# A change to a kernel

A Trainium2 kernel in raw Bass. Each change is traced through the code before it is run; then its result is given, and at the end why.

## The inputs

The reference program's inputs, by name, type and shape:

~~~text
x: float32 [3125, 64]
src: int32 [53125]
dst: int32 [53125]
edge_type_8: int32 [53125]
edge_weight: float32 [53125]
L0_gnn_weight_r: float32 [8, 64, 64]
L1_gnn_W_attn: float32 [64, 128]
L1_gnn_b_attn: float32 [64]
L1_gnn_w_out: float32 [64]
L2_gnn_Wxz: float32 [3, 64, 64]
L2_gnn_bxz: float32 [64]
L2_gnn_Whz: float32 [3, 64, 64]
L2_gnn_bhz: float32 [64]
L2_gnn_Wxr: float32 [3, 64, 64]
L2_gnn_bxr: float32 [64]
L2_gnn_Whr: float32 [3, 64, 64]
L2_gnn_bhr: float32 [64]
L2_gnn_Wxh: float32 [3, 64, 64]
L2_gnn_bxh: float32 [64]
L2_gnn_Whh: float32 [3, 64, 64]
L2_gnn_bhh: float32 [64]
L3_gnn_weight: float32 [64, 64]
L3_gnn_bias: float32 [64]
~~~

## The kernel

This version passes the check below. Parts that the changes do not touch are left out, as marked.

~~~python
from contextlib import ExitStack
import concourse.bass as bass
from concourse import mybir
from concourse.alu_op_type import AluOpType as ALU
F32, I32, BF16, I16 = mybir.dt.float32, mybir.dt.int32, mybir.dt.bfloat16, mybir.dt.int16
ACT = mybir.ActivationFunctionType
AX = mybir.AxisListType
PE_ENGINE = mybir.EngineType.PE
def gnn_kernel(nc, ins, out):
    P = 128
    N, D = ins["x"].shape
    E = ins["src"].shape[0]
    R = ins["L0_gnn_weight_r"].shape[0]
# ... lines 14 to 18 left out
    IT = T // (2 * H)
    assert IT * 2 * H == T and N < NB * P
# ... lines 21 to 24 left out
    BANK = 512
# ... lines 26 to 46 left out
    REGIONS = {"first": (0, FIRST), "mid": (FIRST, FIRST), "high": (MID, FIRST), "last": (3 * FIRST, LAST + 1)}
# ... lines 48 to 62 left out
    ORDER = (("first", "mid", "high", "last"), ("last", "high", "mid", "first"))
# ... lines 64 to 66 left out
    BANKS_OF = {"mid": (0, 1), "high": (2, 3), "first": (4, 5), "last": (6,)}
# ... lines 68 to 73 left out
    EXT_UP = (REGIONS["last"][0] - HIGH) * P
# ... lines 75 to 78 left out
    with ctx:
# ... lines 80 to 151 left out
        col_fine = sb("col_fine", [P, 2 * IT])
# ... lines 153 to 282 left out
        acc = ps("acc", [P, 8 * BANK])
# ... lines 284 to 323 left out
        passes = ["rel", "att"]
# ... lines 325 to 327 left out
        FREED = 2 * IT + 2
        sum_passes = ["rel", "agg"]
        slot_free = {k: sem(f"slot_free_{k}") for k in [*sum_passes, "att"]}
        onehot_ready = {k: sem(f"onehot_ready_{k}") for k in [*sum_passes, "att"]}
# ... lines 332 to 368 left out
        local_here = [sem(f"local_here{h}") for h in range(2)]
# ... lines 370 to 383 left out
        row_picked = sem("row_picked")
        row_turned = sem("row_turned")
        row_taken = sem("row_taken")
        row_made = sem("row_made")
        row_put = sem("row_put")
# ... lines 389 to 419 left out
        def bank_summed(engine, k, i):
            if k == 1 and i in (1, 5):
                engine.wait_ge(slot_done, used_by(1, "mid" if i == 1 else "first"))
            elif k == 1:
# ... lines 424 to 436 left out
        EXT_STAGES = ("high", "last", "last", "high")
        EXT_BLOCKS = {"high": (1, 2), "last": (0, 3)}
# ... lines 439 to 442 left out
        PASS_LOADS = [(k, part, groups) for k in range(2) for part in ORDER[k] if (k, part) != (1, "last")
                      for groups in (PAIRS_OF_GROUPS if part == "last" else SINGLE_GROUPS)]
        KEPT = PASS_SLOTS - len(PAIRS_OF_GROUPS)
        assert len(PASS_LOADS) == 2 * PASS_SLOTS - len(PAIRS_OF_GROUPS) and len(PAIRS_OF_GROUPS) < SLOTS
        def loads_of(k, part):
            return [n for n, load in enumerate(PASS_LOADS) if load[1] == part and (load[0] == k or part == "last")]
        def freed_at(n):
            return n + 1 if n < KEPT else n + 1 + len(PAIRS_OF_GROUPS)
        def used_by(k, part):
            return k * PASS_SLOTS + sum(len(PAIRS_OF_GROUPS if p == "last" else SINGLE_GROUPS)
# ... lines 453 to 455 left out
        LAST_SLOTS = [(g, part) for g in range(NG) for part in ("mid", "first", "high", "last")]
# ... lines 457 to 471 left out
        def _(sp):
            def broadcast_local(key, here):
                with sp.Fori(0, IT) as it:
                    for h in range(2):
                        sp.wait_ge(slot_free[key], it * 2 + h + 1)
# ... lines 477 to 498 left out
            def load_pass(k, reached):
                for part in ORDER[k]:
                    if (k, part) == (1, "last"):
# ... lines 502 to 590 left out
            with sp.Fori(0, ZERO_STEPS) as it:
# ... lines 592 to 594 left out
            for it in range(ZERO_STEPS, IT):
# ... lines 596 to 599 left out
            sp.dma_start(blocks_of(attention_rows), stage[:, :, :]).then_inc(table_stored["att"], 16)
            sp.wait_ge(local_stored, 16)
            sp.wait_ge(lanes_stored, 16)
            broadcast_local("att", local_here)
            sp.wait_ge(slot_free["agg"], FREED)
            sp.wait_ge(needed_ready, 1)
            load_pass(0, {"first": sp.value_load(needed[0:1, 0:1], min_val=16 * FED, max_val=16 * T // 2),
                          "mid": sp.value_load(needed[0:1, 1:2], min_val=16 * FED, max_val=16 * T // 2),
                          "high": sp.value_load(needed[0:1, 2:3], min_val=16 * FED, max_val=16 * T // 2),
                          "last": 16 * T // 2})
# ... lines 610 to 620 left out
        def _(pool):
            last = TC - 1
            pool.memset(raw_dst[:, last, :], 1 << 14).then_inc(raw_cleared, 1)
            pool.memset(raw_src[:, last, :], NODES - 1).then_inc(raw_cleared, 1)
            pool.memset(raw_type[:, last, :], 0).then_inc(raw_cleared, 1)
            pool.memset(raw_weight[:, last, :], 0.0).then_inc(raw_cleared, 1)
# ... lines 627 to 650 left out
            def gather(key, table, ring, width, stores, shares, tiles):
                pool.wait_ge(table_stored[key], 16 * stores)
                with pool.Fori(0, IT) as it:
                    for h in range(2):
                        pool.wait_ge(idx_copied[key], it * 2 + h + 1)
                        for u in range(tiles):
                            if u % (H // shares) == 0:
                                pool.wait_ge(rows_free[key], it * (2 * shares) + (h * shares + u * shares // H + 1))
# ... lines 659 to 662 left out
                            ).then_inc(gathered[key][h], 16)
# ... lines 664 to 667 left out
            def scatter_step(it, first=False, last=False):
                for h in range(2):
                    pool.wait_ge(fed, it * 4 + 2 * h + 2)
                    pool.nop(nofuse=True)
                    for u in range(FED):
                        pool.indirect_dma_start(pairs_by_src, bass.IndirectOffsetOnAxis(ap=fed_idx[:, h, u:u + 1], axis=0),
                                                fed_val[:, h, u:u + 1], None).then_inc(scattered[h], 16)
                        if u == FED // 2:
# ... lines 676 to 679 left out
                            elif not last:
                                pool.wait_ge(scattered[0], it * (16 * FED) + 16 * FED)
                                feed(it + 1, 0)
            def scatter(first, end):
# ... lines 684 to 688 left out
                with pool.Fori(a + 1, b - 1) as it:
                    scatter_step(it)
                scatter_step(b - 1, last=True)
# ... lines 692 to 697 left out
            gather("att", attention_rows, rows2, 2 * D, 1, 1, FETCHED)
# ... lines 699 to 706 left out
        def _(act):
# ... lines 708 to 719 left out
            def feed_relations():
                for h in range(2):
                    copy_indices(idx_rel, 0, h, idx_copied["rel"])
                with act.Fori(0, IT - 1) as it:
# ... lines 724 to 726 left out
            def copy_rows():
                with act.Fori(0, IT) as it:
# ... lines 729 to 732 left out
            def take_sums(key):
                act.wait_ge(slot_free[key], FREED)
# ... lines 735 to 737 left out
            def take_ext(e):
                by_block = ext_t.rearrange("p (j q c) -> p q j c", q=QUADS, c=32)
                if EXT_STAGES[e] == "high":
                    act.wait_ge(slot_done, used_by(e // 2, "high"))
                    for q, i in enumerate(BANKS_OF["high"]):
                        act.activation(by_block[:, 2 * q:2 * q + 2, 1:3], banks[i].rearrange("p (q b c) -> p q b c", q=2, c=32)
                                       [:, :, UPPER:UPPER + 2], ACT.Copy).then_inc(ext_t_ready, 2)
                else:
                    act.wait_ge(slot_done, used_by(e // 2, "last"))
                    for i, j in enumerate(EXT_BLOCKS["last"]):
                        act.activation(by_block[:, :, j], banks[MAIN].rearrange("p (q b c) -> p q b c", q=QUADS, c=32)
                                       [:, :, LAST - 1 + i], ACT.Copy).then_inc(ext_t_ready, 2)
            def take_extra(kind, half):
                for g in range(NG):
                    w = len(blocks_in(g)) * P
                    act.wait_ge(extra_done, extra_at(kind, g))
                    act.activation(h_stack[half * D:(half + 1) * D, g * GT * P:g * GT * P + w],
                                   work[3][half * D:(half + 1) * D, 0:w], ACT.Copy).then_inc(extra_taken, 1)
            def take_banks(k, places):
                for i in (EVACUATED[k][at] for at in places):
                    bank_summed(act, k, i)
                    act.activation(nodes_of(i), bank_cells(i), ACT.Copy).then_inc(bank_by_act, 1)
            def gates(part):
                bs = NODE_PARTS[part]
                act.wait_ge(mm_taken[2], GROUPS_DONE[part])
                act.activation(stage[:, bs, 0:D], stage[:, bs, 0:D], ACT.Sigmoid, scale=-1.0).then_inc(gates_done, 1)
                act.activation(stage[:, bs, D:2 * D], stage[:, bs, D:2 * D], ACT.Tanh).then_inc(gates_done, 1)
            def store_support(part):
                bs = NODE_PARTS[part]
                act.wait_ge(mm_taken[3], GROUPS_DONE[part])
                act.dma_start(blocks_of(support_rows)[:, bs, :], support[:, bs, :]).then_inc(table_stored["gcn"], 16)
            std(0)
            for g in range(-(-PAIRED // GT)):
                w = min(GT, PAIRED - g * GT) * P
                act.wait_ge(pair_turned, g + 1)
                act.activation(hT_pair[:, g * GT * P:g * GT * P + w], work[g % 2][:, 0:w], ACT.Copy).then_inc(pair_taken, 1)
            for b in range(NB):
                act.wait_ge(mm_done[0], b + 1)
                act.activation(relation_stage[:, b, :], table_banks[b % len(table_banks)], ACT.Copy).then_inc(mm_taken[0], 1)
            act.wait_ge(prep_taken, 1)
            feed_relations()
            take_sums("rel")
            act.wait_ge(var_ready, 2)
            act.activation(stat[3][:, :, :], stat[2][:, :, :], ACT.Sqrt).then_inc(std_ready, 1)
            std(2)
            take_turned(0, hT_att, range(NG), work)
            act.wait_ge(mm_taken[1], NG)
            for h in range(2):
                copy_indices(idx_src, 0, h, idx_copied["att"])
# ... lines 787 to 793 stand in the diff
            def attention_step(it, last):
                for h in range(2):
# ... lines 796 to 802 stand in the diff
                    if not last:
                        act.activation(upper_ring[h][:, :], col_upper[:, bass.ds((it + 1) * (2 * H) + h * H, H)], ACT.Copy
                                       ).then_inc(upper_ready, 1)
                    act.activation(msg[h][:, :, :], msg[h][:, :, :], ACT.Tanh).then_inc(tanh_ready, 1)
                    if h == 0:
# ... lines 808 to 813 stand in the diff
            attention_step(IT - 1, True)
            act.wait_ge(expo_ready, 1)
            act.activation(weight_e[:, :], expo[:, :], ACT.Exp).then_inc(weight_ready, 1)
            act.wait_ge(ones_ready, 3)
            copy_rows()
            take_sums("agg")
            std(3)
            take_extra("h", 0)
            take_ext(0)
            take_ext(1)
            take_banks(0, range(0, MAIN + 1, 2))
            take_ext(2)
            take_extra("tx", 1)
            take_ext(3)
            take_banks(1, (0, 2, 4))
            gates(0)
            std(4, NODE_PARTS[0])
            gates(1)
            std(5, NODE_PARTS[1])
            take_banks(1, (6,))
            take_turned(1, h_stack[0:D], groups_of(0), banks)
            gates(2)
            take_turned(1, h_stack[0:D], groups_of(1), banks)
            std(6, NODE_PARTS[2])
            store_support(0)
            store_support(1)
            take_turned(1, h_stack[0:D], groups_of(2), banks)
            store_support(2)
            def take_rows(g):
                n = len(blocks_in(g))
                act.wait_ge(cells_used, sum(1 for m in LAST_SLOTS if m[0] <= g))
                act.activation(sums_t[:, g * BANK:g * BANK + n * P].rearrange("p (b r s) -> p b r s", b=n, s=QUADS),
                               work[g % 2][:, 0:n * P].rearrange("p (s b r) -> p b r s", b=n, s=QUADS),
                               ACT.Copy).then_inc(rows_out, 1)
            for g in range(NG):
                take_rows(g)
        @block.tensor
        def _(pe):
            def turn(s, src, ready, groups, pair):
                pe.wait_ge(h_ready, ready)
                for g in groups:
                    n = s * NG + (g if s == 0 else GROUP_ORDER.index(g))
                    if n >= 2:
                        pe.wait_ge(turn_taken, n - 1)
                    for b in blocks_in(g):
                        c = (b - g * GT) * P
                        t = pe.transpose(pair[n % 2][0:D, c:c + P], src[:, b, :], ident[:, :])
                    t.then_inc(turned, 1)
            def clear(bank):
                return pe.matmul(bank, zeros[:, 0:P], zeros[:, :], start=True, stop=False, skip_group_check=True)
            def clear_sums(key, wait=None):
                if wait is not None:
                    pe.wait_ge(wait, 2)
                for i in range(MAIN + 1):
                    m = clear(banks[i])
                    if i >= MAIN - 1:
                        m.then_inc(slot_free[key], 1)
            def add_up(key):
                with pe.Fori(0, IT) as it:
                    for h in range(2):
                        _, at = nc.values_load_multi_w_load_instructions(
                            block_at[0:1, bass.ds(it * (2 * H) + h * H, H)], engines=[PE_ENGINE], min_val=0, max_val=NB - 1,
                            skip_runtime_bounds_check_because="a node's block, below NB")
                        pe.wait_ge(onehot_ready[key], it * 2 + h + 1)
                        if key == "rel":
                            pe.wait_ge(gathered[key][h], (it + 1) * (16 * H))
                        else:
                            pe.wait_ge(rows_copied, it * 2 + h + 1)
                        for u in range(H):
                            for w in range(2):
                                m = pe.matmul(node_sums[:, bass.ds(at[u] * P + w * P, P)], rows[h][:, u, :],
                                              onehot[h][:, u, w * P:(w + 1) * P],
                                              start=False, stop=False, skip_group_check=True)
                            if key == "rel":
                                if u % (H // 2) == H // 2 - 1:
                                    m.then_inc(rows_free[key], 1)
                                m = pe.matmul(degree_bank[:, degree_at:degree_at + 3 * NB], onehot_lo[h][:, u, :],
                                              hi_parts[h][:, u, :], start=False, stop=False, skip_group_check=True)
                        if key == "rel":
                            pe.wait_ge(dups_read, it * 2 + h + 2)
                            for u in range(H):
                                m = pe.matmul(dup_bank[:, u * 7:(u + 1) * 7], eq[h][:, u, :],
                                              dup_right[:, bass.ds(it * (2 * H) + (h * H + u), 1), :]
                                              .rearrange("p a c -> p (a c)"), start=True, stop=True, skip_group_check=True)
                        m.then_inc(slot_free[key], 1)
            def turn_nodes(k):
                pe.wait_ge(sums_by_act, (k + 1) * (MAIN // 2 + 1))
                pe.wait_ge(sums_by_dve, (k + 1) * (MAIN // 2))
                for b in range(NB):
                    c = b // PER_BANK * BANK + b % PER_BANK * D1
                    t = pe.matmul(acc[:, c:c + D1], sums_t[0:D1, b * P:(b + 1) * P], ident[0:D1, 0:D1],
# ... lines 905 to 910 stand in the diff
                    for c in range(2):
                        n = min(BANK, (COARSE if c == 0 else NB - COARSE) * D - at)
                        m = pe.matmul(grid[:, at:at + n], onehot_t[h][:, (H + c) * P:(H + c + 1) * P],
                                      nodes[:, c * COARSE * D + at:c * COARSE * D + at + n],
                                      start=(c == 0), stop=(c == 1), skip_group_check=True)
# ... lines 916 to 921 stand in the diff
                          ).then_inc(row_made, 1)
            def look_up(key):
                for h in range(2):
# ... lines 925 to 945 stand in the diff
            def carried_of(j, i):
                first, count, q0 = BANK_NODES[i] if i < MAIN else (HIGH, LAST, 0)
                quads = 2 if i < MAIN else QUADS
                at = first * P + q0 * count * 32
                return carried[j][:, at:at + quads * count * 32].rearrange("p (q b c) -> p q b c", q=quads, c=32)
            column_half = [0]
            def next_half():
                column_half[0] ^= 1
                return column_half[0]
            def add_part(k, part, between, inside=lambda x: None):
                quads = QUADS // len(BANKS_OF[part])
                w = region_width(part)
                for n in loads_of(k, part):
                    pass_here(pe, n)
                    for j, g in enumerate(PASS_LOADS[n][2]):
                        bs = blocks_in(g)
                        at = j * QUADS * GT * w
                        cells = slot_mem[:, n % SLOTS, at:at + QUADS * len(bs) * w].rearrange("p (q b c) -> p q b c", q=QUADS, c=w)
                        for x, i in enumerate(BANKS_OF[part]):
                            for b in bs:
                                m = rows_times(banks[i].rearrange("p (q c) -> p q c", c=w), next_half(), T_rows[:, b, :],
                                               cells[:, x * quads:(x + 1) * quads, b - bs.start, :])
                            if part in ("mid", "first") and k == 1 and g == NG - 1 and x == 0:
                                m.then_inc(sums_done, 1)
                            if x == 0 and len(BANKS_OF[part]) == 2:
                                inside(g)
                    m.then_inc(slot_done, 1)
                    between(g)
            def turn_ext(e):
                pe.wait_ge(ext_t_ready, 4 * (e + 1))
                pe.wait_ge(extra_taken, extra_at("ext", e) - 1)
                for x, j in enumerate(EXT_BLOCKS[EXT_STAGES[e]]):
                    t = pe.matmul(work[3][:, x * D:(x + 1) * D], ext_t[:, j * P:(j + 1) * P], fold_ident[:, :],
                                  start=True, stop=True, skip_group_check=True)
                t.then_inc(extra_done, 1)
            def add_carried(e):
                pe.wait_ge(ext_parts_ready, e + 1)
                pe.wait_ge(carried_ready, 2)
                for i in EVACUATED[e // 2]:
                    to = bank_cells(i)
                    for j in EXT_BLOCKS[EXT_STAGES[e]]:
                        for part in range(3):
                            m = rows_times(to, next_half(), ext_parts[:, j, part * D:(part + 1) * D],
                                           carried_of(j, i))
                    if e == 1 or e == 3 and i in (MAIN, 2, 3):
                        m.then_inc(sums_done, 1)
            def turn_extra(kind, src, half, g):
                if extra_at(kind, g) > 1:
                    pe.wait_ge(extra_taken, extra_at(kind, g) - 1)
# ... lines 995 to 1052 left out
            pe.wait_ge(dups_read, 2 * IT + 2)
# ... lines 1054 to 1063 left out
            look_up("att")
# ... lines 1065 to 1100 left out
            add_part(0, "last", lambda x: None)
# ... lines 1102 to 1149 left out
            add_part(1, "last", lambda x: None)
# ... lines 1151 to 1173 left out
            BLOCK_OF = {"first": [*range(FIRST)], "mid": [*range(FIRST, MID)], "high": [*range(MID, HIGH), NB, NB + 1],
                        "last": [*range(HIGH, NB), NB + 2]}
# ... lines 1176 to 1185 left out
                m.then_inc(cells_used, 1)
            def start_rows(g):
                if g >= 2:
                    pe.wait_ge(rows_out, g - 1)
                clear(work[g % 2])
            def turn_out(g):
                pe.wait_ge(rows_out, g + 1)
                if g >= 2:
                    pe.wait_ge(sums_added, g - 1)
                for b in blocks_in(g):
                    t = pe.matmul(work[2 + g % 2][:, (b - g * GT) * D:(b - g * GT + 1) * D], sums_t[:, b * P:(b + 1) * P],
                                  fold_ident[:, :], start=True, stop=True, skip_group_check=True)
                t.then_inc(rows_turned, 1)
            for i, (g, part) in enumerate(LAST_SLOTS):
                if part == "mid":
                    start_rows(g)
                use_slot(i)
                if part == "first" and g > 0:
                    turn_out(g - 1)
            turn_out(NG - 1)
        @block.vector
        def _(dve):
            steps = [0]
            def then(ins):
                steps[0] += 1
                ins.then_inc(vec, 1)
                dve.wait_ge(vec, steps[0])
            def per_node(a, bs=slice(0, NB)):
                return a[:, bs, :].to_broadcast([P, bs.stop - bs.start, D])
            def layernorm(k, sqrt_no, bs=slice(0, NB)):
                xc, sq = xc_of(bs), sq_of(bs)
                then(dve.tensor_reduce(stat[0][:, bs, :], X[:, bs, :], AX.X, ALU.add))
                then(dve.tensor_single_scalar(stat[1][:, bs, :], stat[0][:, bs, :], 1.0 / D, ALU.mult))
                then(dve.tensor_tensor(xc, X[:, bs, :], per_node(stat[1], bs), ALU.subtract))
                then(dve.tensor_tensor(sq, xc, xc, ALU.mult))
                then(dve.tensor_reduce(stat[0][:, bs, :], sq, AX.X, ALU.add))
                dve.tensor_scalar(stat[2][:, bs, :], stat[0][:, bs, :], 1.0 / D, EPS, ALU.mult, ALU.add).then_inc(var_ready, 1)
                dve.wait_ge(std_ready, sqrt_no)
                then(dve.reciprocal(stat[4][:, bs, :], stat[3][:, bs, :]))
                then(dve.tensor_tensor(sq, xc, per_node(stat[4], bs), ALU.mult))
                dve.tensor_single_scalar(Hn[:, bs, :], sq, 0.0, ALU.max).then_inc(h_ready, 1)
            def onehot_rows(key, here, it, h):
                dve.wait_ge(here[h], (it + 1) * 32)
                dve.wait_ge(slot_free[key], it * 2 + h + 1)
                dve.tensor_scalar(onehot_t[h][:, 0:(H + 1) * P], local_ring[h][:, :], iota_part[:, 0:1], None, ALU.is_equal)
                dve.tensor_scalar(onehot_t[h][:, (H + 1) * P:(H + 2) * P], local_ring[h][:, H * P:(H + 1) * P],
                                  iota_part[:, 1:2], None, ALU.is_equal).then_inc(onehot_ready[key], 1)
                dve.tensor_scalar(fine_hot[:, h, :], iota_row[:, 0:COARSE], col_fine[:, bass.ds(it * 2 + h, 1)], None,
                                  ALU.is_equal).then_inc(fine_ready, 1)
# ... lines 1235 to 1240 stand in the diff
                dve.tensor_reduce(found_row, grid_hot.rearrange("p f d -> p d f"), AX.X, ALU.add).then_inc(row_picked, 1)
            def take_dups(it, h):
                got = dup_bank[:, 0:7 * H].rearrange("p (u k) -> p u k", k=7)
                cols = bass.ds(it * (2 * H) + h * H, H)
                dve.tensor_reduce(dup_val[:, cols], got[:, :, 0:3], AX.X, ALU.add)
                return dve.tensor_tensor(dup_seen[:, cols, :], got[:, :, 3:7],
                                         dup_mask[:, :].unsqueeze(1).to_broadcast([P, H, 4]), ALU.mult)
            def relation_step(it):
                for h in range(2):
                    cols = bass.ds(it * (2 * H) + h * H, H)
                    dve.wait_ge(slot_free["rel"], it * 2 + h + 1)
                    take_dups(it, h)
                    dve.tensor_tensor(onehot_hi[h], iota_bank.unsqueeze(1).to_broadcast([P, H, NB]),
                                      col_hi[:, cols].unsqueeze(2).to_broadcast([P, H, NB]),
                                      ALU.is_equal).then_inc(hi_ready, 1)
                    dve.wait_ge(keys_here[h], (it + 1) * 16)
                    for u in range(H):
                        col = bass.ds(it * (2 * H) + (h * H + u), 1)
                        o = dve.tensor_scalar(eq[h][:, u, :], key_ring[h][:, u * P:(u + 1) * P], col_key[:, col], None,
                                              ALU.is_equal)
                    o.then_inc(keys_read, 1)
                    dve.wait_ge(hi_ready, it * 2 + h + 2)
                    for k in range(3):
                        o = dve.tensor_tensor(hi_parts[h][:, :, k * NB:(k + 1) * NB], onehot_hi[h],
                                              degree_parts[:, cols, k:k + 1].to_broadcast([P, H, NB]), ALU.mult)
                    o.then_inc(dups_read, 1)
                    for u in range(H):
                        col = bass.ds(it * (2 * H) + (h * H + u), 1)
                        dve.tensor_scalar(onehot[h][:, u, :], iota_bf[:, :], col_local[:, col], None, ALU.is_equal)
                        o = dve.tensor_scalar(onehot_lo[h][:, u, :], iota_bf[:, 0:P], col_lo[:, col], None, ALU.is_equal)
                    o.then_inc(onehot_ready["rel"], 1)
            def relation_hots():
                dve.sem_inc(rows_free["rel"], 4)
                dve.sem_inc(keys_read, 2)
                dve.wait_ge(table_stored["rel"], 16 * 5)
                dve.tensor_copy(iota_bank, iota_row[:, 0:NB]).then_inc(hi_ready, 1)
                dve.wait_ge(hi_ready, 1)
                with dve.Fori(0, IT - 1) as it:
                    relation_step(it)
                dve.wait_ge(dups_read, 2 * (IT - 1))
                indices(col_key, idx_by_src, slice(0, EARLY))
                relation_step(IT - 1)
            def weighted_hots():
                with dve.Fori(0, IT) as it:
                    for h in range(2):
                        dve.wait_ge(slot_free["agg"], it * 2 + h + 1)
                        for u in range(H):
                            col = bass.ds(it * (2 * H) + (h * H + u), 1)
                            o = dve.tensor_scalar(onehot[h][:, u, :], iota_bf[:, :], col_local[:, col], weight_e[:, col],
                                                  ALU.is_equal, ALU.mult)
                        o.then_inc(onehot_ready["agg"], 1)
# ... lines 1292 to 1294 left out
            def node_parts(to):
                n = whole_banks // PER_BANK
                got = acc[:, 0:n * BANK].rearrange("p (a x) -> p a x", a=n)[:, :, 0:PER_BANK * D1]
                left = acc[:, n * BANK:n * BANK + (NB - whole_banks) * D1]
                return ((to[:, 0:whole_banks, :].rearrange("p (a j) c -> p a j c", a=n),
                         got.rearrange("p a (j c) -> p a j c", c=D1)),
                        (to[:, whole_banks:NB, :], left.rearrange("p (j c) -> p j c", c=D1)))
            def take_sums(key):
                dve.wait_ge(slot_free[key], FREED)
# ... lines 1304 to 1310 left out
            def divided_sums(key):
                then(dve.reciprocal(stat[4][:, :, :], stat[0 if key == "rel" else 1][:, :, :]))
                for (to, got), (by, _) in zip(node_parts(xc), node_parts(stat[4])):
                    dve.tensor_tensor(to, got[..., 0:D], by.to_broadcast([*to.shape]), ALU.mult
                                      ).then_inc(sums_taken[key], 1)
                dve.wait_ge(sums_taken[key], 2)
# ... lines 1317 to 1322 left out
            def indices(key, out, ts):
                seen_from = dup_seen[:, 2 * H + ts.start:2 * H + ts.stop, :]
                then(dve.tensor_reduce(seen[:, ts], seen_from, AX.X, ALU.add))
                then(dve.tensor_tensor(key_off[:, ts], key[:, ts], dump_at[:, ts], ALU.subtract))
# ... lines 1327 to 1381 left out
            dve.sem_inc(rows_derived, 1)
# ... lines 1383 to 1388 left out
            dve.sem_inc(rows_derived, 1)
# ... lines 1390 to 1410 left out
            then(dve.tensor_scalar(row_width, row_col, float(REGIONS["last"][0] * P),
                                   float(region_width("last") - region_width("first")), ALU.is_ge, ALU.mult))
# ... lines 1413 to 1457 left out
            relation_hots()
            dve.wait_ge(slot_free["rel"], FREED - 1)
            take_dups(IT, 0).then_inc(dups_read, 1)
            dve.wait_ge(slot_free["rel"], FREED)
            take_dups(IT, 1).then_inc(dups_read, 1)
            take_sums("rel")
            dve.wait_ge(dups_read, 2 * IT + 2)
            indices(col_key, idx_by_src, slice(EARLY, T))
            take_counts(0)
            then(dve.tensor_single_scalar(stat[0][:, :, :], count[:, :, :], 1.0, ALU.max))
            then(dve.tensor_single_scalar(stat[1][:, :, :], count[:, :, :], 1.0, ALU.min))
            divided_sums("rel")
            then(dve.tensor_single_scalar(sq[:, :, :], xc[:, :, :], 1.0 - KEEP, ALU.mult))
            then(dve.scalar_tensor_tensor(xc[:, :, :], Hn[:, :, :], KEEP, sq[:, :, :], ALU.mult, ALU.add))
            then(dve.scalar_tensor_tensor(sq[:, :, :], xc[:, :, :], 0.0, Hn[:, :, :], ALU.max, ALU.subtract))
            then(dve.tensor_tensor(xc[:, :, :], sq[:, :, :], per_node(stat[1]), ALU.mult))
            then(dve.tensor_tensor(sq[:, :, :], xc[:, :, :], Hn[:, :, :], ALU.add))
            then(dve.tensor_tensor(X[:, :, :], X[:, :, :], sq[:, :, :], ALU.add))
            then(dve.tensor_reduce(stat[5][:, :, :], degree_bank[:, degree_at:degree_at + 3 * NB].rearrange("p (k b) -> p b k", k=3), AX.X, ALU.add))
            then(dve.tensor_single_scalar(stat[1][:, :, :], stat[5][:, :, :], 0.0, ALU.is_gt))
            then(dve.tensor_tensor(stat[0][:, :, :], stat[5][:, :, :], stat[1][:, :, :], ALU.mult))
            then(dve.tensor_scalar(stat[4][:, :, :], stat[1][:, :, :], -1.0, 1.0, ALU.mult, ALU.add))
            dve.tensor_tensor(stat[2][:, :, :], stat[0][:, :, :], stat[4][:, :, :], ALU.add).then_inc(var_ready, 1)
            dve.wait_ge(std_ready, 2)
            then(dve.reciprocal(stat[0][:, :, :], stat[3][:, :, :]))
            then(dve.tensor_tensor(dis[:, :, :], stat[0][:, :, :], stat[1][:, :, :], ALU.mult))
            then(dve.tensor_single_scalar(neg_dis[:, :, :], dis[:, :, :], -1.0, ALU.mult))
            dve.tensor_tensor(neg_dis2[:, :, :], neg_dis[:, :, :], dis[:, :, :], ALU.mult)
            dve.tensor_single_scalar(twice_neg_dis[:, :, :], neg_dis[:, :, :], 2.0, ALU.mult)
            layernorm(1, 3)
            for g in range(NG):
                bs = slice(g * GT, min((g + 1) * GT, NB))
                n = bs.stop - bs.start
                dve.wait_ge(mm_done[1], g + 1)
                got = work[2 + g % 2][:, 0:n * 2 * D].rearrange("p (b a j) -> p b a j", b=n, a=2)
                dve.tensor_copy(stage[:, bs, 0:D], got[:, :, 0, :])
                dve.tensor_tensor(attend_dst[:, bs, :], got[:, :, 1, :], b_attn[:, :].unsqueeze(1).to_broadcast([P, n, D]),
                                  ALU.add).then_inc(mm_taken[1], 1)
            dve.wait_ge(h_ready, 2)
            dve.tensor_copy(stage[:, :, D:2 * D], Hn[:, :, :]).then_inc(table_staged, 1)
            dve.wait_ge(mm_taken[1], NG)
            dve.wait_ge(lanes_stored, 16)
            dve.memset(edge_rows[:, :, D:D1], 1.0).then_inc(ones_ready, 1)
            then(dve.scalar_tensor_tensor(rest[0][:, 0, :], w_out[:, :], -1.0, w_out[:, :], ALU.mult, ALU.max))
            then(dve.tensor_reduce(above[:, :], rest[0][:, 0, :], AX.X, ALU.add))
            then(dve.tensor_scalar(above[:, :], above[:, :], 1.0 + 2.0 ** -10, 1.0, ALU.mult, ALU.add))
            then(dve.tensor_copy(w_out_bank, w_out[:, :]))
            dve.sem_inc(rows_free["att"], 2)
            dve.sem_inc(bank_read, 2)
# ... lines 1507 to 1519 stand in the diff
                    dve.nop(nofuse=True)
                    dve.copy_predicated(both[:, :, 0], upper_ring[h][:, :].unsqueeze(2).to_broadcast([P, H, D]), both[:, :, 1]
                                        ).then_inc(picked, 1)
                    dve.wait_ge(picked, it * 2 + h + 1)
                    dve.tensor_tensor(msg[h][:, :, :], both[:, :, 0], rows2[h][:, :, 0:D], ALU.add).then_inc(bank_read, 1)
# ... lines 1525 to 1536 stand in the diff
                                      ).then_inc(prod_ready, 1)
# ... lines 1538 to 1546 stand in the diff
            dve.wait_ge(scores_turned, 1)
            dve.tensor_copy(V[:, 0:TC - 1, :], work[0][:, 0:(TC - 1) * P].rearrange("p (c e) -> p c e", c=TC - 1))
            then(dve.tensor_copy(V[0:TL, TC - 1, :], work[0][0:TL, (TC - 1) * P:TC * P]))
            def flat(a):
                return a.rearrange("p c e -> p (c e)")
            def scans():
                dve.tensor_tensor_scan(flat(prefix), same, flat(V), 0.0, ALU.mult, ALU.max)
                return dve.tensor_tensor_scan(flat(suffix)[:, ::-1], same_next[:, ::-1], flat(V)[:, ::-1], 0.0,
                                              ALU.mult, ALU.max)
            scans().then_inc(edge_vals_ready, 1)
            dve.memset(carry_f[0:1, :, :], 0.0)
            then(dve.memset(carry_b[0:1, :, :], 0.0))
            dve.tensor_tensor(carry_f[0:1, 0, 1:T], link[:, 1:T], whole[:, 0:T - 1], ALU.mult)
            dve.tensor_tensor(carry_b[0:1, 0, 0:T - 1], link[:, 1:T], whole[:, 1:T], ALU.mult)
            dve.wait_ge(edge_vals_turned, 1)
            dve.tensor_tensor(carry_f[0:1, 1, 1:T], link[:, 1:T], work[2][0:1, 0:T - 1], ALU.mult)
            then(dve.tensor_tensor(carry_b[0:1, 1, 0:T - 1], link[:, 1:T], work[3][0:1, 1:T], ALU.mult))
            dve.tensor_tensor_scan(carries[:, 0, :], carry_f[0:1, 0, :], carry_f[0:1, 1, :], 0.0, ALU.mult, ALU.max)
            dve.tensor_tensor_scan(carries[:, 1, :][:, ::-1], carry_b[0:1, 0, :][:, ::-1], carry_b[0:1, 1, :][:, ::-1],
                                   0.0, ALU.mult, ALU.max).then_inc(carries_ready, 1)
            dve.wait_ge(carries_turned, 1)
            dve.tensor_copy(carry_cols[:, :, 0:TC - 1], work[1][:, 0:2 * TC].rearrange("p (i c) -> p i c", i=2)[:, :, 0:TC - 1])
            then(dve.tensor_copy(carry_cols[0:TL, :, TC - 1:TC],
                                 work[1][0:TL, 0:2 * TC].rearrange("p (i c) -> p i c", i=2)[:, :, TC - 1:TC]))
            for i, e in enumerate((0, P - 1)):
                for rows_, cs in ((P, slice(0, TC - 1)), (TL, slice(TC - 1, TC))):
                    then(dve.tensor_tensor(V[0:rows_, cs, e], V[0:rows_, cs, e], carry_cols[0:rows_, i, cs], ALU.max))
            then(scans())
            dve.tensor_tensor(flat(prefix), flat(prefix), flat(suffix), ALU.max).then_inc(max_ready, 1)
            dve.wait_ge(max_turned, 1)
            then(dve.tensor_scalar(shift, work[3][:, 0:T], above[:, 0:1], None, ALU.subtract))
            dve.tensor_tensor(expo, score[:, :], shift, ALU.subtract).then_inc(expo_ready, 1)
            dve.wait_ge(weight_ready, 1)
            weighted_hots()
            take_sums("agg")
            take_counts(1)
            then(dve.tensor_single_scalar(stat[0][:, :, :], count[:, :, :], 0.0, ALU.is_equal))
            then(dve.tensor_tensor(stat[1][:, :, :], stat[0][:, :, :], count[:, :, :], ALU.add))
            divided_sums("agg")
            then(dve.tensor_tensor(X[:, :, :], X[:, :, :], xc, ALU.add))
            layernorm(2, 4)
            dve.wait_ge(h_ready, 3)
            dve.tensor_tensor(T_rows, Hn[:, :, :], per_node(dis), ALU.mult).then_inc(rows_scaled, 1)
            then(dve.tensor_tensor(bias_cheb[:, :, :], b_cheb[:, 0, :, :], b_cheb[:, 1, :, :], ALU.add))
            then(dve.tensor_tensor(w_stack[0:D, :, :], w_stack[0:D, :, :], w_last[0:D, :, :], ALU.subtract))
            carry_nodes()
            split_ext(0)
            split_ext(1)
            take_banks(0, range(1, MAIN + 1, 2))
# ... lines 1596 to 1665 left out
            for i, (g, part) in enumerate(LAST_SLOTS):
                turn_slot(i)
                if part == "last" and g >= 2:
# ... lines 1669 to 1688 left out
~~~

## The check

Each version is built for the chip and then run in the instruction-level simulator with its race detector on. The run must end, and the outputs must be finite and agree with the reference within bounds. A version can fail by a data race, a semaphore race, a deadlock, NaN or inf, wrong values, a read of memory that it has not written, or a refusal by the build. The simulator fills memory that was never written with NaN and refuses most reads of bytes that still belong to an earlier tile.

## Change 1, to the kernel above

~~~diff
--- before.py
+++ after.py
@@ -787,7 +787,7 @@
                 act.activation(upper_ring[h][:, :], col_upper[:, h * H:(h + 1) * H], ACT.Copy).then_inc(upper_ready, 1)
             act.wait_ge(idx_ready, 2)
             def take_row(it, h):
-                act.wait_ge(row_turned, it * 2 + h + 1)
+                act.wait_ge(row_turned, it * 2 + h + 2)
                 act.activation(found_row_t[0:D, :], row_t_bank, ACT.Copy).then_inc(row_taken, 1)
                 act.wait_ge(row_made, it * 2 + h + 1)
                 act.activation(rows2[h][:, FETCHED, :], row_bank, ACT.Copy).then_inc(row_put, 1)
@@ -796,7 +796,7 @@
                     act.wait_ge(gathered["att"][h], (it + 1) * (16 * FETCHED))
                     if not last:
                         copy_indices(idx_src, it + 1, h, idx_copied["att"])
-                    act.wait_ge(row_put, it * 2 + h + 1)
+                    act.wait_ge(row_put, it * 2 + h + 2)
                     act.activation(edge_rows[:, bass.ds(it * (2 * H) + h * H, H), 0:D], rows2[h][:, :, D:2 * D],
                                    ACT.Copy).then_inc(rows_kept, 1)
                     act.wait_ge(bank_read, it * 2 + h + 3)
@@ -808,6 +808,7 @@
                         take_row(it, 1)
                     elif not last:
                         take_row(it + 1, 0)
+            act.sem_inc(row_put, 1)
             take_row(0, 0)
             with act.Fori(0, IT - 1) as it:
                 attention_step(it, False)
@@ -905,6 +906,7 @@
                                   start=True, stop=True, skip_group_check=True)
                 t.then_inc(nodes_turned, 1)
             def fetch(it, h):
+                pe.wait_ge(onehot_ready["att"], it * 2 + h + 1)
                 pe.wait_ge(grid_read, it * 2 + h + 1)
                 nodes = Hn[:, :, :].rearrange("p b d -> p (b d)")
                 for at in range(0, COARSE * D, BANK):
@@ -916,6 +918,7 @@
                 m.then_inc(grid_done, 1)
             def turn_row(it, h):
                 pe.wait_ge(row_picked, it * 2 + h + 1)
+                pe.wait_ge(row_put, it * 2 + h + 1)
                 pe.matmul(row_t_bank, found_row, ident[:, :], start=True, stop=True, skip_group_check=True).then_inc(row_turned, 1)
                 pe.wait_ge(row_taken, it * 2 + h + 1)
                 pe.matmul(row_bank, found_row_t[0:D, :], w_beside[0:D, :], start=True, stop=True, skip_group_check=True
@@ -925,21 +928,27 @@
                     for i in range(2):
                         m = pe.matmul(found[h][:, i * BANK:(i + 1) * BANK], zeros[:, 0:P], zeros[:, :], start=True, stop=True)
                     m.then_inc(slot_free[key], 1)
-                with pe.Fori(0, IT) as it:
+                def look_step(it, last):
                     for h in range(2):
                         _, at = nc.values_load_multi_w_load_instructions(
                             block_at[0:1, bass.ds(it * (2 * H) + h * H, H)], engines=[PE_ENGINE],
                             min_val=0, max_val=NB - 1,
                             skip_runtime_bounds_check_because="a node's block, below NB")
-                        pe.wait_ge(onehot_ready[key], it * 2 + h + 1)
-                        fetch(it, h)
                         pe.wait_ge(bank_read, it * 2 + h + 1)
                         for u in range(H):
                             there = attend_dst[:, :, :].rearrange("p b c -> p (b c)")[:, bass.ds(at[u] * D, 2 * D)]
                             m = pe.matmul(found[h][:, u * 2 * D:(u + 1) * 2 * D], onehot_t[h][:, u * P:(u + 1) * P], there,
                                           start=True, stop=True, skip_group_check=True)
                         m.then_inc(slot_free[key], 1)
+                        if h == 0:
+                            fetch(it, 1)
+                        elif not last:
+                            fetch(it + 1, 0)
                         turn_row(it, h)
+                fetch(0, 0)
+                with pe.Fori(0, IT - 1) as it:
+                    look_step(it, False)
+                look_step(IT - 1, True)
             def rows_times(out, half, rows_, cells):
                 return pe.matmul(out[half * D:(half + 1) * D], rows_, cells, start=False, stop=False,
                                  skip_group_check=True)
@@ -1235,6 +1244,7 @@
             def pick_row(it, h):
                 dve.wait_ge(fine_ready, it * 2 + h + 1)
                 dve.wait_ge(grid_done, it * 2 + h + 1)
+                dve.wait_ge(row_turned, it * 2 + h + 1)
                 dve.tensor_tensor(grid_hot, grid.rearrange("p (f d) -> p f d", d=D),
                                   fine_hot[:, h, :].unsqueeze(2).to_broadcast([P, COARSE, D]), ALU.mult).then_inc(grid_read, 1)
                 dve.wait_ge(grid_read, it * 2 + h + 2)
@@ -1507,13 +1517,19 @@
             dve.wait_ge(table_stored["att"], 16)
             dve.tensor_copy(w_beside[0:D, 0:D], w_attn_t[:, 0, :])
             dve.tensor_copy(w_beside[0:D, D:2 * D], ident[0:D, 0:D]).then_inc(grid_read, 1)
+            dve.sem_inc(row_turned, 1)
             for h in range(2):
                 onehot_rows("att", local_here, 0, h)
             pick_row(0, 0)
-            def score_step(it, last):
+            onehot_rows("att", local_here, 1, 0)
+            def score_step(it, left):
                 for h in range(2):
+                    if h == 0:
+                        pick_row(it, 1)
+                    elif left > 0:
+                        pick_row(it + 1, 0)
                     dve.wait_ge(gathered["att"][h], (it + 1) * (16 * FETCHED))
-                    dve.wait_ge(row_put, it * 2 + h + 1)
+                    dve.wait_ge(row_put, it * 2 + h + 2)
                     dve.wait_ge(slot_free["att"], it * 2 + h + 3)
                     dve.wait_ge(upper_ready, it * 2 + h + 1)
                     both = found[h].rearrange("p (t w d) -> p t w d", t=H, w=2)
@@ -1525,12 +1541,8 @@
                     dve.wait_ge(bank_read, it * 2 + h + 3)
                     dve.wait_ge(rows_kept, it * 2 + h + 1)
                     dve.sem_inc(rows_free["att"], 1)
-                    if not last:
-                        onehot_rows("att", local_here, it + 1, h)
-                    if h == 0:
-                        pick_row(it, 1)
-                    elif not last:
-                        pick_row(it + 1, 0)
+                    if left > h:
+                        onehot_rows("att", local_here, it + 1 + h, 1 - h)
                     dve.wait_ge(tanh_ready, it * 2 + h + 1)
                     dve.tensor_tensor(rest[h][:, :, :], msg[h][:, :, :],
                                       w_out_bank.unsqueeze(1).to_broadcast([P, H, D]), ALU.mult
@@ -1538,9 +1550,10 @@
                     dve.wait_ge(prod_ready, it * 2 + h + 1)
                     dve.tensor_reduce(score[:, bass.ds(it * (2 * H) + h * H, H)], rest[h][:, :, :], AX.X, ALU.add
                                       ).then_inc(scores_ready, 1)
-            with dve.Fori(0, IT - 1) as it:
-                score_step(it, False)
-            score_step(IT - 1, True)
+            with dve.Fori(0, IT - 2) as it:
+                score_step(it, 2)
+            for it in (IT - 2, IT - 1):
+                score_step(it, IT - 1 - it)
             dve.wait_ge(scores_ready, 2 * IT)
             dve.memset(V[:, TC - 1, :], 0.0)
             dve.tensor_scalar(shifted, score[:, :], above[:, 0:1], None, ALU.add).then_inc(shifted_ready, 1)
~~~

### Trace

1. Hunks in order, with s = it*2+h as step number (0 to 2·IT−1).
- ACT `take_row`: `row_turned` wait becomes s+2.
- ACT `attention_step`: `row_put` wait becomes s+2.
- ACT: `act.sem_inc(row_put, 1)` before `take_row(0, 0)`.
- PE `fetch`: takes over the `onehot_ready["att"]` wait.
- PE `turn_row`: new wait `row_put >= s+1`.
- PE `look_up`: `fetch(0,0)` peeled; step s runs found matmuls s, fetch(s+1), turn_row(s). Touches `grid`, `found[h]`, `onehot_t[h]`.
- DVE `pick_row`: new wait `row_turned >= s+1`; touches `grid_hot`, `found_row`.
- DVE: `dve.sem_inc(row_turned, 1)`; `onehot_rows(…, 1, 0)` added to the prologue; step s starts with pick(s+1), ends with onehot(s+3); the loop runs IT−2 trips plus two peeled.

2. Counts. `row_turned`: seed 1, plus 1 per first matmul of turn_row; after turn_row(s) it is s+2, which `take_row(s)` waits for. `row_put`: seed 1, plus 1 per take_row; after take_row(s) it is s+2, matching the ACT and DVE waits. PE turn_row(s) waits s+1, that is take_row(s−1) finished, or the seed for s=0. `grid_read`: seed 1 from the `w_beside` copy, s+2 after pick(s).

3. Are the two seeds ordered before the other engine's increments? turn_row(0) waits `row_picked >= 1`, raised by pick(0), which DVE issues after `dve.sem_inc(row_turned, 1)`. The `row_put` seed and its increments all come from ACT, the seed first, and take_row(0)'s increment sits behind waits issued later. A wait `row_turned >= 1` or `row_put >= 1` can only be first met by the seed. No ambiguity there.

4. The new prologue line. Engine orders at the start:
- DVE: onehot(0), onehot(1), pick(0), onehot(2), then step 0.
- PE: clears of `found[0]`, `found[1]` (`slot_free["att"]` reaches 2), fetch(0), found matmuls 0 (`slot_free` 3), fetch(1), turn_row(0).
`onehot_rows(…, 1, 0)` waits `here[0] >= 64` and `slot_free >= 3`. The second needs found matmuls 0, which wait `bank_read >= 1` (seed 2) and follow fetch(0), needing `onehot_ready >= 1` and `grid_read >= 1`; both are already raised. The first needs SP's step 2 in `broadcast_local`, which waits `slot_free >= 3`, the same event. The DMA lines of `broadcast_local` are left out. Nothing here waits on later DVE work.

5. Does step 0 deadlock? DVE pick(1) waits `fine_ready >= 2` (onehot(1)), `grid_done >= 2` (fetch(1), needing `onehot_ready >= 2` and `grid_read >= 2` from pick(0)), `row_turned >= 2` (turn_row(0), needing `row_picked >= 1` and the seed). All met. Then `row_put >= 2`: turn_row(0) raises `row_turned`, ACT copies, `row_taken` 1, PE second matmul, `row_made` 1, ACT `row_put` 2. `slot_free >= 3` holds. At the step's end onehot(3) waits `slot_free >= 4`: found matmuls 1, after turn_row(0), with `bank_read >= 2` from the seed. Step 0 completes.

6. Middle step, s=5 (it=2, h=1). DVE pick(6) needs fetch(6), which PE issues after found matmuls 5 (`bank_read >= 6`, raised in DVE step 3) and which needs `onehot_ready >= 7` (onehot(6), end of DVE step 3) and `grid_read >= 7` (pick(5), DVE step 4). It needs `row_turned >= 7`, turn_row(5): `row_picked >= 6`, `row_put >= 6` from take_row(4), which ACT runs at the end of its step 3, after `bank_read >= 6`. `row_put >= 7` needs take_row(5), after ACT step 4, whose `bank_read >= 7` came from DVE step 4. At the end, onehot(8) waits `slot_free >= 9`: found matmuls 6, needing `bank_read >= 7` and turn_row(5) issued. Every edge points to earlier DVE work, so the chain advances.

7. Last trips. it=IT−2, left=1: h=0 builds onehot(IT−1, 1), the last; h=1 has `1 > 1` false; picks (IT−2,1) and (IT−1,0) run. it=IT−1, left=0: pick(IT−1,1) only. In the loop, left=2 and it ≤ IT−3 reach at most onehot(IT−1, 0). Totals are 2·IT onehots, picks, fetches and turns; the final `row_put` is 2·IT+1, equal to the last wait. `slot_free["att"]` ends at 2·IT+2.

8. Can onehot(n) overwrite `onehot_t[n%2]` under PE reads? Its wait `slot_free >= n+1` means found matmuls n−2 are complete. fetch(n−2) was issued before them, and the Trainium skill (PSUM — Partial Sum Buffer) states that matmuls start and complete in program order. The next readers, fetch(n) and found matmuls n, follow `onehot_ready >= n+1`, on the second of the two `onehot_t` writes, as fetch(n) precedes found n on PE. The wait moved with the fetch and still covers both.

9. `fine_hot[:, h]`: onehot(s+3) writes the parity that pick(s+1) read at the start of step s. `dve.wait_ge(grid_read, it * 2 + h + 2)` inside pick waits out that read. In the prologue onehot(2) follows pick(0) in the same way. onehot(s+2)'s column has the other parity and survives until pick(s+2).

10. `grid`: fetch(s+1) writes after `grid_read >= s+2`, pick(s)'s multiply done; pick reads after `grid_done`. `found_row`: pick(s+1) writes after `row_turned >= s+2`, PE's read in turn_row(s) complete. That new wait closes the hazard the earlier pick creates.

11. `grid_hot` write-after-read: pick(s+1)'s multiply follows pick(s)'s reduce, known complete through `row_picked`, turn_row(s), `row_turned`. Ordered.

12. `row_t_bank`, `row_bank`, `found_row_t`. turn_row(s) writes `row_t_bank` after `row_put >= s+1`, so ACT has finished both reads of take_row(s−1), whichever bank they share. ACT writes `found_row_t` after `row_turned >= s+2`, later in PE order than the second matmul of s−1 that read it.

13. PSUM bank conflicts from the new overlap? The placement of `grid`, `found`, `row_t_bank`, `row_bank` and `w_out_bank` in banks is left out. New overlaps: fetch(s+1) against ACT's `row_bank` read of take_row(s−1) is possible; turn_row(s) against pick(s+1)'s `grid` read is excluded for the first matmul by `row_turned`, not for the second matmul or ACT's copies. These collide only if `grid` shares a bank with the row banks, which no printed line shows. `grid_hot` and `found_row` aliasing of `msg` or `rest` is likewise unseen.

14. `local_ring[h]`: SP reloads for step n+2 after `slot_free >= n+3`, found matmuls n, which follow `onehot_ready >= n+1`; DVE's ring reads for n are done. `rows2[h][:, FETCHED]`: take_row(s+1) follows ACT's wait `bank_read >= s+3`, beyond DVE's read in step s−1. PE's later work after `look_up` is left out; turn_row(last) follows the last pick.

15. The counts balance, no cycle appears, and every printed buffer has an ordering wait. The riskiest new access is pick(s+1) writing `found_row` while turn_row(s) reads it, closed by `dve.wait_ge(row_turned, it * 2 + h + 1)`. The residual risk is a bank shared by `grid` and the row banks. A pass is expected.

Verdict before the run: it passes the check (chance of passing: 77 in 100).

### Result

The version passed the check. It also gave the right result on a Trainium2 chip.

## Why change 1 passed

A near version failed with a data race:

~~~text
PsumBankConflict: PSUM bank conflict (core 0): PE WRITE(acc) and the earlier Activation READ(acc) both use PSUM bank 3, partitions 0-31, and nothing orders them: the earlier instruction is Activation instruction #101 and engine PE is only synchronized with Activation instructions through #100.
Prior Instruction I-1155 : ACT Activation wait:S[row_made]>=1 out=[dt.float32@rings_set+6816:[[10016, 128], [1, 128]]] in=[dt.float32@acc_set+1664:[[4096, 128], [1, 128]], 0, 1, 0] func=ActivationFunctionType.Copy  update:S[row_put]++1
[cut]
~~~

From that version to this one:

~~~diff
--- before.py
+++ after.py
@@ -797,5 +797,5 @@
                     if not last:
                         copy_indices(idx_src, it + 1, h, idx_copied["att"])
-                    act.wait_ge(row_put, it * 2 + h + 1)
+                    act.wait_ge(row_put, it * 2 + h + 2)
                     act.activation(edge_rows[:, bass.ds(it * (2 * H) + h * H, H), 0:D], rows2[h][:, :, D:2 * D],
                                    ACT.Copy).then_inc(rows_kept, 1)
@@ -809,4 +809,5 @@
                     elif not last:
                         take_row(it + 1, 0)
+            act.sem_inc(row_put, 1)
             take_row(0, 0)
             with act.Fori(0, IT - 1) as it:
@@ -918,4 +919,5 @@
             def turn_row(it, h):
                 pe.wait_ge(row_picked, it * 2 + h + 1)
+                pe.wait_ge(row_put, it * 2 + h + 1)
                 pe.matmul(row_t_bank, found_row, ident[:, :], start=True, stop=True, skip_group_check=True).then_inc(row_turned, 1)
                 pe.wait_ge(row_taken, it * 2 + h + 1)
@@ -1528,5 +1530,5 @@
                         pick_row(it + 1, 0)
                     dve.wait_ge(gathered["att"][h], (it + 1) * (16 * FETCHED))
-                    dve.wait_ge(row_put, it * 2 + h + 1)
+                    dve.wait_ge(row_put, it * 2 + h + 2)
                     dve.wait_ge(slot_free["att"], it * 2 + h + 3)
                     dve.wait_ge(upper_ready, it * 2 + h + 1)
~~~

The weakest place is PSUM bank 3. In the near version's message the earlier access, I-1155, waits `row_made>=1` and raises `row_put`: the `row_bank` copy of `take_row(0, 0)`. It reads `acc` from element 1664 = 3·512 + 128, inside bank 3. The PE write is cut from the message; it is likely the first matmul of `turn_row(0, 1)` into `row_t_bank`, the first PE write behind the added wait. PE knew ACT only through #100, likely the copy that raises `row_taken`.

The rule is in the message and in the Trainium skill, "PSUM — Partial Sum Buffer": two engines on one bank and quadrant collide even at different columns. The two agree.

With s = it*2+h, the original kernel ran pick(s+1) after DVE's `row_put` wait of step s, so `row_picked` carried ACT's finished read to PE. The change moves that pick ahead of the wait, and the chain is lost.

`pe.wait_ge(row_put, it * 2 + h + 1)` restores it. With `act.sem_inc(row_put, 1)` the count is s+1 after take_row(s−1), so turn_row(1) waits for 2, which I-1155's copy supplies here, and turn_row(0) passes on the seed. The ACT and DVE waits move to `+ 2` so that they still mean take_row(s).

The trace in hindsight. Step 12 decided it: `row_put >= s+1` holds turn_row(s) behind both ACT reads "whichever bank they share". Step 15 ranked the `found_row` write as riskiest; the near run faults for want of PE's `row_put` wait instead, and no run without DVE's `row_turned` wait is shown.

Step 13 rested on the left-out bank placement and aliasing; steps 4 and 14 on the left-out DMA lines of `broadcast_local`, and step 14 on PE's later work. The message places `row_bank` in bank 3. The pass settles, for the simulator's detector, that fetch(s+1) and pick(s+1) do not conflict with the row banks and that no aliasing race appears.

To carry over. When a pipelining change moves a step ahead of a semaphore wait on its engine, list the orderings that other engines inherited through that wait. Check each PSUM write for a wait on the last reader of its bank, not only of its own columns.
